# A change to a kernel

A Trainium2 kernel in Tile for eight cores. Each change is traced through the code before it is run; then its result is given, and at the end why.

## The inputs

From the reference program:

~~~python
kernel_name = 'mk_xattn_seq_d2_seqx_r8_ee323d'
~~~

The reference program's inputs, by name, type and shape, before any split over the cores:

~~~text
x: bfloat16 [16, 56, 128]
ctx_768: bfloat16 [16, 1500, 96]
L0_xattn_w_qkv: bfloat16 [128, 384]
L0_xattn_b_qkv: bfloat16 [384]
L0_xattn_w_so: bfloat16 [128, 128]
L0_xattn_b_so: bfloat16 [128]
L0_xattn_w_q: bfloat16 [128, 128]
L0_xattn_b_q: bfloat16 [128]
L0_xattn_w_k: bfloat16 [96, 128]
L0_xattn_b_k: bfloat16 [128]
L0_xattn_w_v: bfloat16 [96, 128]
L0_xattn_b_v: bfloat16 [128]
L0_xattn_w_co: bfloat16 [128, 128]
L0_xattn_b_co: bfloat16 [128]
L0_xattn_w1: bfloat16 [128, 512]
L0_xattn_b1: bfloat16 [512]
L0_xattn_w2: bfloat16 [512, 512]
L0_xattn_b2: bfloat16 [512]
L0_xattn_w3: bfloat16 [512, 128]
L0_xattn_b3: bfloat16 [128]
L0_xattn_ln_g: bfloat16 [128]
L0_xattn_ln_b: bfloat16 [128]
L1_xattn_Wq: bfloat16 [128, 1024]
L1_xattn_Wk: bfloat16 [96, 1024]
L1_xattn_Wv: bfloat16 [96, 1024]
L1_xattn_Wo: bfloat16 [1024, 128]
L1_xattn_bo: bfloat16 [128]
L1_xattn_gamma: bfloat16 [128]
L1_xattn_beta: bfloat16 [128]
~~~

## The kernel

This version passes the check below.

~~~python
import numpy as np
import concourse.bass as bass
import concourse.tile as tile
from concourse import mybir
from concourse.masks import make_identity
BF = mybir.dt.bfloat16
F32 = mybir.dt.float32
ALU = mybir.AluOpType
AX = mybir.AxisListType
ACT = mybir.ActivationFunctionType
ET = mybir.EngineType
NT, TK = 12, 125
NQ = 56
EPS = 1e-5
ALL = slice(0, 128)
def input_shard_spec():
    return {
        "x": (("core_a", "core_b", "hbm"), None, None),
        "ctx_768": (("core_a", "core_b", "hbm"), None, None),
    }
class K:
    pass
def load_all(tc, ins, pool, k):
    nc = tc.nc
    g = lambda n: ins["L0_xattn_" + n]
    h = lambda n: ins["L1_xattn_" + n]
    def t(name, shape, dt=BF):
        tt = pool.tile(shape, dt, name=name)
        setattr(k, name, tt)
        return tt
    def col(v):
        return v[:].rearrange("(p o) -> p o", o=1)
    def bc(v):
        return v[:].rearrange("(o n) -> o n", o=1).to_broadcast((128, 128))
    sp, ac, gp = nc.sync, nc.scalar, nc.gpsimd
    t("xt", [128, 128])
    nc.vector.memset(k.xt[:], 0.0)
    t("ident", [128, 128])
    make_identity(nc, k.ident[:])
    for b in range(2):
        sp.dma_start(out=k.xt[64 * b:64 * b + NQ, :], in_=ins["x"][b])
    t("wqkv", [128, 384])
    ac.dma_start(out=k.wqkv[:], in_=g("w_qkv")[:])
    t("bqkv", [128, 3])
    sp.dma_start(out=k.bqkv[:], in_=g("b_qkv")[:].rearrange("(c p) -> p c", p=128))
    m = np.zeros((128, 12), np.float32)
    for p in range(128):
        m[p, (p // 8) % 4] = 1.0 / np.sqrt(8.0)
        m[p, 4 + (p // 8) % 8] = 1.0 / np.sqrt(8.0)
    mtab = nc.inline_tensor(m, name="mask_tab")
    t("masks", [128, 12], F32)
    gp.dma_start(out=k.masks[:], in_=mtab[:])
    t("ctx", [TK, 2, NT, 97])
    def ldctx(b, eng):
        eng.dma_start(out=k.ctx[:, b, :, 0:96], in_=ins["ctx_768"][b].rearrange("(p t) c -> p t c", t=NT))
    ldctx(0, ac)
    t("wk", [96, 128])
    sp.dma_start(out=k.wk[:], in_=g("w_k")[:])
    t("wv", [96, 128])
    sp.dma_start(out=k.wv[:], in_=g("w_v")[:])
    t("wso", [128, 128])
    ac.dma_start(out=k.wso[:], in_=g("w_so")[:])
    t("cols", [128, 7])
    cs = [g("ln_g"), g("ln_b"), g("b_q"), g("b_k"), g("b_v"), h("gamma"), h("beta")]
    order = [3, 0, 1, 2, 4, 5, 6]
    for i in order[:4]:
        sp.dma_start(out=k.cols[:, i:i + 1], in_=col(cs[i]))
    t("wq", [128, 128])
    sp.dma_start(out=k.wq[:], in_=g("w_q")[:])
    t("bso_bc", [128, 128])
    gp.dma_start(out=k.bso_bc[:], in_=bc(g("b_so")))
    for n, v in (("lng_bc", g("ln_g")), ("lnb_bc", g("ln_b")), ("bco_bc", g("b_co"))):
        t(n, [128, 128])
        gp.dma_start(out=getattr(k, n)[:], in_=bc(v))
    ldctx(1, sp)
    t("Wq", [128, 1024])
    sp.dma_start(out=k.Wq[:], in_=h("Wq")[:])
    t("Wk", [96, 1024])
    sp.dma_start(out=k.Wk[:], in_=h("Wk")[:])
    t("wco", [128, 128])
    sp.dma_start(out=k.wco[:], in_=g("w_co")[:])
    for i in order[4:]:
        sp.dma_start(out=k.cols[:, i:i + 1], in_=col(cs[i]))
    t("w1", [128, 512])
    sp.dma_start(out=k.w1[:], in_=g("w1")[:])
    t("b12", [128, 2, 4])
    sp.dma_start(out=k.b12[:, 0, :], in_=g("b1")[:].rearrange("(p c) -> p c", c=4))
    sp.dma_start(out=k.b12[:, 1, :], in_=g("b2")[:].rearrange("(p c) -> p c", c=4))
    t("w2", [128, 4, 512])
    sp.dma_start(out=k.w2[:], in_=g("w2")[:].rearrange("(p c) n -> p c n", c=4))
    t("w3", [128, 4, 128])
    sp.dma_start(out=k.w3[:], in_=g("w3")[:].rearrange("(p c) n -> p c n", c=4))
    t("Wv", [96, 1024])
    sp.dma_start(out=k.Wv[:], in_=h("Wv")[:])
    t("Wo", [64, 16, 128])
    sp.dma_start(out=k.Wo[:], in_=h("Wo")[:].rearrange("(h d) n -> d h n", d=64))
    for n, v in (("b3_bc", g("b3")), ("bo_bc", h("bo"))):
        t(n, [128, 128])
        sp.dma_start(out=getattr(k, n)[:], in_=bc(v))
def init_small(tc, pool, k):
    nc = tc.nc
    gp = nc.gpsimd
    def z(name, shape, dt=BF, val=0.0):
        tt = pool.tile(shape, dt, name=name)
        setattr(k, name, tt)
        gp.memset(tt[:], val)
        return tt
    z("half", [128, 1], F32, -0.5)
    z("recs", [128, 64], F32, 1.0)
    z("va", [128, 16, 18])
    for b in range(2):
        gp.memset(k.va[64 * b:64 * b + NQ, :, 9 * b + 8:9 * b + 9], 1.0)
    z("saT", [128, 2, 64])
    k.vx = pool.tile([TK, 2, NT, 8, 17], BF, name="vx")
    gp.memset(k.vx[:, 0, :, :, 16:17], 1.0)
    k.P0 = []
    for i in range(4):
        tt = pool.tile([128, 16, 64], BF, name="P0_%d" % i)
        gp.memset(tt[:, :, NQ:64], 1.0)
        k.P0.append(tt)
    k.P1 = [pool.tile([128, 896], BF, name="P1_%d" % i) for i in range(4)]
    gp.memset(k.vx[:, 1, :, :, 16:17], 1.0)
    gp.memset(k.ctx[:, :, :, 96:97], 1.0)
def init_late(tc, pool, k):
    nc = tc.nc
    gp = nc.gpsimd
    def z(name, shape, dt=BF, val=0.0):
        tt = pool.tile(shape, dt, name=name)
        setattr(k, name, tt)
        gp.memset(tt[:], val)
        return tt
    k.lnb_co = pool.tile([128, 128], F32, name="lnb_co")
    gp.tensor_tensor(out=k.lnb_co[:], in0=k.lnb_bc[:], in1=k.bco_bc[:], op=ALU.add)
    z("mine", [128, 128])
    for b in range(2):
        z("TT%d" % b, [128, 2, 128])
        z("n2_%d" % b, [128, 128])
        z("n4_%d" % b, [128, 128])
        z("h2T%d" % b, [128, 4, 128])
        z("UT%d" % b, [96, 18, 64])
    k.par = pool.tile([128, 2], F32, name="par")
    k.lnb_3 = pool.tile([128, 128], F32, name="lnb_3")
def stats(tc, P, k, src, sl, nm):
    nc = tc.nc
    st = P.w.tile([128, 6], F32, name="st" + nm)
    nc.vector.bn_stats(out=st[sl, :], in_=src)
    mv = P.w.tile([128, 2], F32, name="mv" + nm)
    nc.vector.bn_aggr(out=mv[sl, :], in_=st[sl, :])
    ve = P.w.tile([128, 1], F32, name="ve" + nm)
    nc.gpsimd.tensor_scalar(out=ve[sl, :], in0=mv[sl, 1:2], scalar1=EPS, scalar2=None, op0=ALU.add)
    rs = P.w.tile([128, 1], F32, name="rs" + nm)
    nc.gpsimd.tensor_tensor(out=rs[sl, :], in0=ve[sl, :], in1=k.half[sl, :], op=ALU.pow)
    return mv, rs
def normed(tc, dst, src, mv, rs, sl):
    tc.nc.vector.tensor_scalar(out=dst[sl, :], in0=src, scalar1=mv[sl, 0:1], scalar2=rs[sl, 0:1],
                               op0=ALU.subtract, op1=ALU.mult)
def prep_ctxT(tc, P, k, b, eng):
    nc = tc.nc
    for t0 in (0, 6):
        ps = P.m.tile([128, 1024], BF, name="mps")
        for i in range(6):
            nc.tensor.transpose(out=ps[0:96, i * 128:i * 128 + TK], in_=k.ctx[:, b, t0 + i, 0:96],
                                identity=k.ident[0:TK, 0:TK])
        src = ps[0:96, 0:768].rearrange("p (t x) -> p t x", x=128)[:, :, 0:TK]
        dst = k.ctxT[0:96, b, t0:t0 + 6, :]
        if eng is nc.scalar:
            eng.copy(out=dst, in_=src)
        else:
            eng.tensor_copy(out=dst, in_=src)
        yield
def prep_k(tc, P, k, b, pool, nm, act):
    nc = tc.nc
    for i in range(3):
        ps = pool.tile([128, 512], F32, name=nm)
        nc.tensor.matmul(out=ps[:, 0:500], lhsT=k.wk[:],
                         rhs=k.ctxT[0:96, b, 4 * i:4 * i + 4, :].rearrange("p t n -> p (t n)"), start=True, stop=True)
        dst = k.kcT[:, b, 4 * i:4 * i + 4, :].rearrange("p t n -> p (t n)")
        if act:
            nc.scalar.activation(out=dst, in_=ps[:, 0:500], func=ACT.Identity, bias=k.cols32[:, 0:1])
        else:
            nc.vector.tensor_scalar(out=dst, in0=ps[:, 0:500], scalar1=k.cols[:, 3:4], scalar2=None, op0=ALU.add)
        yield
def prep_v(tc, P, k, b, pool, nm, act):
    nc = tc.nc
    for i in range(3):
        ps = pool.tile([128, 512], F32, name=nm)
        for j in range(4):
            nc.tensor.matmul(out=ps[0:TK, j * 128:(j + 1) * 128], lhsT=k.ctxT[0:96, b, 4 * i + j, :], rhs=k.wv[:],
                             start=(j == 0), stop=True, skip_group_check=True)
        dst = k.vx[:, b, 4 * i:4 * i + 4, :, 0:16]
        src = ps[0:TK, :].rearrange("p (t c e) -> p t c e", t=4, c=8)
        if act:
            nc.scalar.copy(out=dst, in_=src)
        else:
            nc.vector.tensor_copy(out=dst, in_=src)
        yield
def prep_G1(tc, P, k, pool):
    nc = tc.nc
    WqT = pool.tile([128, 8, 128], BF, name="WqT")
    WkT = pool.tile([128, 8, 96], BF, name="WkT")
    ps = P.m.tile([128, 1024], BF, name="mps")
    for j in range(8):
        nc.tensor.transpose(out=ps[:, j * 128:(j + 1) * 128], in_=k.Wq[:, j * 128:(j + 1) * 128], identity=k.ident[:])
    nc.vector.tensor_copy(out=WqT[:].rearrange("p j n -> p (j n)"), in_=ps[:])
    yield
    ps = P.m.tile([128, 1024], BF, name="mps")
    for j in range(8):
        nc.tensor.transpose(out=ps[:, j * 128:j * 128 + 96], in_=k.Wk[:, j * 128:(j + 1) * 128],
                            identity=k.ident[0:96, 0:96])
    nc.vector.tensor_copy(out=WkT[:], in_=ps[:].rearrange("p (j n) -> p j n", n=128)[:, :, 0:96])
    yield
    k.G1 = pool.tile([128, 2, 8, 96], BF, name="G1")
    for half in range(2):
        pp = [P.m.tile([128, 512], F32, name="mps") for _ in range(2)]
        for jj in range(4):
            j = half * 4 + jj
            for par in range(2):
                nc.tensor.matmul(out=pp[par][:, jj * 96:(jj + 1) * 96], lhsT=WqT[64 * par:64 * par + 64, j, :],
                                 rhs=WkT[64 * par:64 * par + 64, j, :], start=(jj == 0), stop=True,
                                 skip_group_check=True)
        for par in range(2):
            nc.vector.tensor_copy(out=k.G1[:, par, half * 4:half * 4 + 4, :].rearrange("p j n -> p (j n)"),
                                  in_=pp[par][:, 0:384])
        yield
def prep_M1(tc, P, k, pool):
    nc = tc.nc
    WvT = pool.tile([64, 16, 96], BF, name="WvT")
    for half in range(2):
        ps = P.m.tile([128, 1024], BF, name="mps")
        for hh in range(8):
            h = half * 8 + hh
            nc.tensor.transpose(out=ps[0:64, hh * 128:hh * 128 + 96], in_=k.Wv[:, h * 64:(h + 1) * 64],
                                identity=k.ident[0:96, 0:96])
        nc.vector.tensor_copy(out=WvT[:, half * 8:half * 8 + 8, :],
                              in_=ps[0:64, :].rearrange("p (j n) -> p j n", n=128)[:, :, 0:96])
        yield
    k.M1 = pool.tile([96, 16, 128], BF, name="M1")
    for q in range(4):
        ps = P.m.tile([128, 512], F32, name="mps")
        for hh in range(4):
            h = q * 4 + hh
            nc.tensor.matmul(out=ps[0:96, hh * 128:(hh + 1) * 128], lhsT=WvT[:, h, :], rhs=k.Wo[:, h, :],
                             start=(hh == 0), stop=True, skip_group_check=True)
        nc.vector.tensor_scalar(out=k.M1[:, q * 4:q * 4 + 4, :].rearrange("p j n -> p (j n)"), in0=ps[0:96, :],
                                scalar1=0.125, scalar2=None, op0=ALU.mult)
        yield
def prep_wco(tc, P, k, pool):
    nc = tc.nc
    k.wcop = pool.tile([128, 2, 128], BF, name="wcop")
    for par in range(2):
        nc.gpsimd.tensor_scalar(out=k.wcop[:, par, :], in0=k.wco[:], scalar1=k.par[:, par:par + 1], scalar2=None,
                                op0=ALU.mult)
    nc.gpsimd.tensor_tensor(out=k.lnb_3[:], in0=k.lnb_bc[:], in1=k.b3_bc[:], op=ALU.add)
def self_attn(tc, P, k, truemax, bg):
    nc = tc.nc
    w, sc, mp = P.w, P.sc, P.m
    def step(n=1):
        for _ in range(n):
            next(bg, None)
    ps = mp.tile([128, 1024], BF, name="mps")
    nc.tensor.transpose(out=ps[:, 0:128], in_=k.xt[:], identity=k.ident[:])
    xT = w.tile([128, 128], BF, name="xT")
    nc.vector.tensor_copy(out=xT[:], in_=ps[:, 0:128])
    pq = mp.tile([128, 512], F32, name="mps")
    for i in range(2):
        nc.tensor.matmul(out=pq[:, i * 128:(i + 1) * 128], lhsT=k.wqkv[:, i * 128:(i + 1) * 128], rhs=xT[:],
                         start=(i == 0), stop=True, skip_group_check=True)
    pv = mp.tile([128, 512], F32, name="mps")
    nc.tensor.matmul(out=pv[:, 0:128], lhsT=xT[:], rhs=k.wqkv[:, 256:384], start=True, stop=True)
    kT = w.tile([128, 128], BF, name="kT")
    nc.vector.tensor_scalar(out=kT[:], in0=pq[:, 128:256], scalar1=k.bqkv[:, 1:2], scalar2=None, op0=ALU.add)
    qbd = w.tile([128, 4, 128], BF, name="qbd")
    nc.vector.scalar_tensor_tensor(
        out=qbd[:], in0=pq[:, 0:128].unsqueeze(1).to_broadcast((128, 4, 128)), scalar=k.bqkv[:, 0:1],
        in1=k.masks[:, 0:4].unsqueeze(2).to_broadcast((128, 4, 128)), op0=ALU.add, op1=ALU.mult)
    for b in range(2):
        rows = slice(64 * b, 64 * b + NQ)
        nc.vector.tensor_copy(out=k.va[rows, :, 9 * b:9 * b + 8],
                              in_=pv[rows, 0:128].rearrange("p (h d) -> p h d", d=8))
    Pe = w.tile([128, 4, 4, NQ], BF, name="Pe")
    if not truemax:
        for gp in range(2):
            s = sc.tile([128, 2, 512], F32, name="scps")
            for gi in range(2):
                g = gp * 2 + gi
                r = slice(32 * g, 32 * g + 32)
                for b in range(2):
                    nc.tensor.matmul(
                        out=s[64 * b:64 * b + 64, gi, 0:256].rearrange("p (j q) -> p j q", j=4),
                        lhsT=kT[r, 64 * b:64 * b + 64], rhs=qbd[r, :, 64 * b:64 * b + 64], start=True, stop=True)
            nc.scalar.activation(out=Pe[:, 2 * gp:2 * gp + 2, :, :],
                                 in_=s[:, :, 0:256].rearrange("p g (j q) -> p g j q", j=4)[:, :, :, 0:NQ],
                                 func=ACT.Exp)
    else:
        nc.vector.memset(Pe[:], 0.0)
        for gp in range(2):
            s = sc.tile([128, 2, 512], F32, name="scps")
            for gi in range(2):
                g = gp * 2 + gi
                r = slice(32 * g, 32 * g + 32)
                for b in range(2):
                    for j in range(4):
                        nc.tensor.matmul(out=s[64 * b:64 * b + 64, gi, j * NQ:(j + 1) * NQ],
                                         lhsT=qbd[r, j, 64 * b:64 * b + 64], rhs=kT[r, 64 * b:64 * b + NQ],
                                         start=(j == 0), stop=True, skip_group_check=True)
            sv = s[:, :, 0:4 * NQ].rearrange("p g (j q) -> p g j q", j=4)
            mx = w.tile([128, 2, 4], F32, name="samx")
            nc.vector.tensor_reduce(out=mx[:], in_=sv, axis=AX.X, op=ALU.max)
            sd = w.tile([128, 2, 4, NQ], F32, name="sasd")
            nc.vector.tensor_tensor(out=sd[:], in0=sv, in1=mx[:].unsqueeze(3).to_broadcast((128, 2, 4, NQ)),
                                    op=ALU.subtract)
            pn = w.tile([128, 2, 4, NQ], BF, name="sapn")
            nc.scalar.activation(out=pn[:], in_=sd[:], func=ACT.Exp)
            pt = mp.tile([128, 1024], BF, name="mps")
            for gi in range(2):
                for j in range(4):
                    for b in range(2):
                        rows = slice(64 * b, 64 * b + NQ)
                        c0 = (gi * 4 + j) * 64
                        nc.tensor.transpose(out=pt[rows, c0:c0 + NQ], in_=pn[rows, gi, j, :],
                                            identity=k.ident[rows, 64 * b:64 * b + NQ])
            for b in range(2):
                rows = slice(64 * b, 64 * b + NQ)
                nc.vector.tensor_copy(out=Pe[rows, 2 * gp:2 * gp + 2, :, :],
                                      in_=pt[rows, 0:512].rearrange("p (g j q) -> p g j q", g=2, j=4)[:, :, :, 0:NQ])
    step(2)
    po = mp.tile([128, 512], F32, name="mps")
    for hh in range(16):
        nc.tensor.matmul(out=po[0:NQ, hh * 18:(hh + 1) * 18], lhsT=Pe[:, hh // 4, hh % 4, :], rhs=k.va[:, hh, :],
                         start=(hh == 0), stop=True, skip_group_check=True)
    pov = po[0:NQ, 0:288].rearrange("p (h b e) -> p h b e", b=2, e=9)
    rec = k.recs[0:NQ, 0:32].rearrange("p (h b) -> p h b", b=2)
    nc.vector.reciprocal(out=rec, in_=pov[:, :, :, 8])
    sa = w.tile([NQ, 2, 16, 8], BF, name="sa")
    nc.vector.tensor_tensor(
        out=sa[:], in0=pov[:, :, :, 0:8].rearrange("p h b d -> p b h d"),
        in1=rec.rearrange("p h b -> p b h").unsqueeze(3).to_broadcast((NQ, 2, 16, 8)), op=ALU.mult)
    step(2)
    ps = mp.tile([128, 1024], BF, name="mps")
    for b in range(2):
        nc.tensor.transpose(out=ps[:, 64 * b:64 * b + NQ], in_=sa[:, b, :, :].rearrange("p h d -> p (h d)"),
                            identity=k.ident[0:NQ, 0:NQ])
    nc.vector.tensor_scalar(out=k.saT[:, :, 0:NQ], in0=ps[:, 0:128].rearrange("p (b q) -> p b q", b=2)[:, :, 0:NQ],
                            scalar1=k.bqkv[:, 2:3], scalar2=None, op0=ALU.add)
    step(1)
    po = mp.tile([128, 512], F32, name="mps")
    nc.tensor.matmul(out=po[:, 0:128], lhsT=k.saT[:].rearrange("p b q -> p (b q)"), rhs=k.wso[:], start=True, stop=True)
    hres = w.tile([128, 128], F32, name="hres1")
    nc.vector.tensor_tensor(out=hres[:], in0=po[:, 0:128], in1=k.xb[:], op=ALU.add)
    mv, rs = stats(tc, P, k, hres[:], ALL, "1")
    n1 = w.tile([128, 128], BF, name="n1")
    normed(tc, n1, hres[:], mv, rs, ALL)
    step(2)
    ps = mp.tile([128, 1024], BF, name="mps")
    nc.tensor.transpose(out=ps[:, 0:128], in_=n1[:], identity=k.ident[:])
    x1T = w.tile([128, 128], BF, name="x1T")
    nc.vector.tensor_scalar(out=x1T[:], in0=ps[:, 0:128], scalar1=k.cols[:, 0:1], scalar2=k.cols[:, 1:2],
                            op0=ALU.mult, op1=ALU.add)
    x1b = w.tile([128, 128], F32, name="x1b")
    nc.gpsimd.tensor_tensor(out=x1b[:], in0=n1[:], in1=k.lng_bc[:], op=ALU.mult)
    nc.gpsimd.tensor_tensor(out=x1b[:], in0=x1b[:], in1=k.lnb_co[:], op=ALU.add)
    step(20)
    pq = mp.tile([128, 512], F32, name="mps")
    nc.tensor.matmul(out=pq[:, 0:128], lhsT=k.wq[:], rhs=x1T[:], start=True, stop=True)
    qbs = []
    for b in range(2):
        qb = w.tile([128, 8, NQ], BF, name="q0bd%d" % b)
        nc.vector.scalar_tensor_tensor(
            out=qb[:], in0=pq[:, 64 * b:64 * b + NQ].unsqueeze(1).to_broadcast((128, 8, NQ)), scalar=k.cols[:, 2:3],
            in1=k.masks[:, 4:12].unsqueeze(2).to_broadcast((128, 8, NQ)), op0=ALU.add, op1=ALU.mult)
        qbs.append(qb)
    return x1b, qbs
class Attend0:
    layer = 0
    def __init__(self, tc, P, k, b, qb):
        self.__dict__.update(locals())
    def S(self, t):
        nc, k, b = self.tc.nc, self.k, self.b
        s = self.P.sc.tile([128, 2, 512], F32, name="scps")
        qf = self.qb[:].rearrange("p j q -> p (j q)")
        for hf in range(2):
            r = slice(64 * hf, 64 * hf + 64)
            nc.tensor.matmul(out=s[0:TK, hf, 0:448], lhsT=k.kcT[r, b, t, :], rhs=qf[r, :], start=True, stop=True)
        pt = k.P0[t % 4]
        nc.scalar.activation(out=pt[0:TK, :, 0:NQ].rearrange("p (f h) q -> p f h q", f=2),
                             in_=s[0:TK, :, 0:448].rearrange("p f (h q) -> p f h q", q=NQ), func=ACT.Exp)
    def acc_tiles(self):
        self.acc = [self.P.acc.tile([128, 512], F32, name="accps%d" % i) for i in range(2)]
    def AV(self, t):
        if t == 0:
            self.acc_tiles()
        for c in range(8):
            self.av(t, c, self.k.P0[t % 4][:, 2 * c:2 * c + 2, :].rearrange("p h q -> p (h q)"))
    def av(self, t, c, lhsT):
        nc, k = self.tc.nc, self.k
        for i, r in enumerate((slice(0, 64), slice(64, TK))):
            nc.tensor.matmul(out=self.acc[i][:, c * 17:(c + 1) * 17], lhsT=lhsT[r, :], rhs=k.vx[r, self.b, t, c, :],
                             start=(t == 0 and c == 0), stop=(t == NT - 1), skip_group_check=True)
    def slow(self):
        nc, k, w, P, b = self.tc.nc, self.k, self.P.w, self.P, self.b
        qs = w.tile([128, 8, 128], BF, name="qs")
        nc.vector.memset(qs[:], 0.0)
        for par in range(2):
            for half in range(2):
                pass
        qsh = w.tile([128, 16, 64], BF, name="qsh")
        nc.vector.memset(qsh[:], 0.0)
        for hf in range(2):
            r = slice(64 * hf, 64 * hf + 64)
            nc.vector.tensor_copy(out=qsh[r, 8 * hf:8 * hf + 8, 0:NQ], in_=self.qb[r, :, :])
        self.acc_tiles()
        for c in range(8):
            slow_chunk(self, c, lambda c: qsh[:, 2 * c:2 * c + 2, :].rearrange("p h q -> p (h q)"), k.kcT, 128)
    def post(self):
        tc, P, k, b = self.tc, self.P, self.k, self.b
        nc = tc.nc
        w, mp = P.w, P.m
        sl = slice(64 * b, 64 * b + NQ)
        c0 = w.tile([128, 8, 17], F32, name="c0")
        nc.vector.tensor_copy(out=c0[:].rearrange("p c e -> p (c e)"), in_=self.acc[0][:, 0:136])
        nc.vector.tensor_tensor(out=c0[:].rearrange("p c e -> p (c e)"), in0=self.acc[1][:, 0:136],
                                in1=c0[:].rearrange("p c e -> p (c e)"), op=ALU.add)
        rec = k.recs[:, 32 + 8 * b:40 + 8 * b]
        nc.vector.reciprocal(out=rec, in_=c0[:, :, 16])
        U = w.tile([128, 8, 16], BF, name="U0")
        nc.vector.tensor_tensor(out=U[:], in0=c0[:, :, 0:16], in1=rec.unsqueeze(2).to_broadcast((128, 8, 16)),
                                op=ALU.mult)
        yield
        yield
        ps = mp.tile([128, 1024], BF, name="mps")
        nc.tensor.transpose(out=ps[:, 0:128], in_=U[:].rearrange("p c e -> p (c e)"), identity=k.ident[:])
        TT = getattr(k, "TT%d" % b)
        nc.vector.tensor_scalar(out=TT[:, :, 64 * b:64 * b + NQ],
                                in0=ps[:, 0:128].rearrange("p (a q) -> p a q", a=2)[:, :, 0:NQ],
                                scalar1=k.cols[:, 4:5], scalar2=None, op0=ALU.add)
        yield
        po = mp.tile([128, 512], F32, name="mps")
        for par in range(2):
            nc.tensor.matmul(out=po[:, 0:128], lhsT=TT[:, par, :], rhs=k.wcop[:, par, :], start=(par == 0),
                             stop=(par == 1))
        h2 = w.tile([128, 128], F32, name="h2")
        nc.vector.tensor_tensor(out=h2[sl, :], in0=po[sl, 0:128], in1=self.x1b[sl, :], op=ALU.add)
        mv, rs = stats(tc, P, k, h2[sl, :], sl, "2")
        n2 = getattr(k, "n2_%d" % b)
        normed(tc, n2, h2[sl, :], mv, rs, sl)
        yield
        yield
        yield
        x2b = w.tile([128, 128], F32, name="x2b")
        nc.gpsimd.tensor_tensor(out=x2b[sl, :], in0=n2[sl, :], in1=k.lng_bc[sl, :], op=ALU.mult)
        nc.gpsimd.tensor_tensor(out=x2b[sl, :], in0=x2b[sl, :], in1=k.lnb_3[sl, :], op=ALU.add)
        def tr(n, g, bb, nm):
            ps = mp.tile([128, 1024], BF, name="mps")
            nc.tensor.transpose(out=ps[:, 0:128], in_=n[:], identity=k.ident[:])
            xT = w.tile([128, NQ], BF, name=nm)
            nc.vector.tensor_scalar(out=xT[:], in0=ps[:, 64 * b:64 * b + NQ], scalar1=k.cols[:, g:g + 1],
                                    scalar2=k.cols[:, bb:bb + 1], op0=ALU.mult, op1=ALU.add)
            return xT
        x2T = tr(n2, 0, 1, "x2T")
        yield
        w1v = k.w1[:].rearrange("p (n c) -> p c n", c=4)
        w2v = k.w2[:].rearrange("p a (n c) -> p a c n", c=4)
        def ff(li, mms):
            ph = mp.tile([128, 512], F32, name="mps")
            nc.tensor.matmul(out=ph[:, 0:4 * NQ].rearrange("p (c q) -> p c q", c=4), lhsT=k.ident[:],
                             rhs=k.b12[:, li, :].unsqueeze(2).to_broadcast((128, 4, NQ)), start=True, stop=False,
                             skip_group_check=True)
            for c in range(4):
                mms(ph[:, c * NQ:(c + 1) * NQ], c)
            return ph
        def m1(o, c):
            nc.tensor.matmul(out=o, lhsT=w1v[:, c, :], rhs=x2T[:], start=False, stop=True, skip_group_check=True)
        ph = ff(0, m1)
        h1T = w.tile([128, 4, NQ], BF, name="h1T")
        nc.vector.tensor_scalar(out=h1T[:].rearrange("p c q -> p (c q)"), in0=ph[:, 0:4 * NQ], scalar1=0.0,
                                scalar2=None, op0=ALU.max)
        yield
        def m2(o, c):
            for kc in range(4):
                nc.tensor.matmul(out=o, lhsT=w2v[:, kc, c, :], rhs=h1T[:, kc, :], start=False, stop=(kc == 3),
                                 skip_group_check=True)
        ph = ff(1, m2)
        h2T = getattr(k, "h2T%d" % b)
        nc.vector.tensor_scalar(out=h2T[:, :, 64 * b:64 * b + NQ],
                                in0=ph[:, 0:4 * NQ].rearrange("p (c q) -> p c q", c=4), scalar1=0.0, scalar2=None,
                                op0=ALU.max)
        yield
        po = mp.tile([128, 512], F32, name="mps")
        for kc in range(4):
            nc.tensor.matmul(out=po[:, 0:128], lhsT=h2T[:, kc, :], rhs=k.w3[:, kc, :], start=(kc == 0), stop=(kc == 3))
        h3 = w.tile([128, 128], F32, name="h3")
        nc.vector.tensor_tensor(out=h3[sl, :], in0=po[sl, 0:128], in1=x2b[sl, :], op=ALU.add)
        mv, rs = stats(tc, P, k, h3[sl, :], sl, "3")
        x3 = w.tile([128, 128], F32, name="x3")
        normed(tc, x3, h3[sl, :], mv, rs, sl)
        nc.vector.tensor_tensor(out=x3[sl, :], in0=x3[sl, :], in1=k.lng_bc[sl, :], op=ALU.mult)
        nc.vector.tensor_tensor(out=x3[sl, :], in0=x3[sl, :], in1=k.lnb_bc[sl, :], op=ALU.add)
        mv, rs = stats(tc, P, k, x3[sl, :], sl, "4")
        n4 = getattr(k, "n4_%d" % b)
        normed(tc, n4, x3[sl, :], mv, rs, sl)
        self.x3b = w.tile([128, 128], F32, name="x3b")
        nc.gpsimd.tensor_tensor(out=self.x3b[sl, :], in0=x3[sl, :], in1=k.bo_bc[sl, :], op=ALU.add)
        yield
        yield
        yield
        yield
        yield
        hT = tr(n4, 5, 6, "hT")
        yield
        self.qp = w.tile([96, 896], BF, name="qp1")
        for hf in range(2):
            ps = mp.tile([128, 512], F32, name="mps")
            for hh in range(8):
                h = hf * 8 + hh
                nc.tensor.matmul(out=ps[0:96, hh * NQ:(hh + 1) * NQ], lhsT=k.G1[:, h % 2, h // 2, :], rhs=hT[:],
                                 start=(hh == 0), stop=True, skip_group_check=True)
            nc.vector.tensor_copy(out=self.qp[:, hf * 448:(hf + 1) * 448], in_=ps[0:96, 0:448])
            yield
def slow_chunk(at, c, lhs, kT, kd):
    nc, k, w, P, b = at.tc.nc, at.k, at.P.w, at.P, at.b
    ss = []
    mx = w.tile([128, 3], F32, name="mx")
    for i, nk in enumerate((2, 1)):
        s = P.sc.tile([128, 2, 512], F32, name="scps")
        for u in range(nk):
            t0 = (2 * i + u) * 4
            nc.tensor.matmul(out=s[:, u, 0:500], lhsT=lhs(c), rhs=kT[0:kd, b, t0:t0 + 4, :].rearrange("p t n -> p (t n)"),
                             start=True, stop=True)
        nc.vector.tensor_reduce(out=mx[:, i:i + 1], in_=s[:, 0:nk, 0:500], axis=AX.XY, op=ALU.max)
        ss.append(s)
    nc.vector.tensor_reduce(out=mx[:, 2:3], in_=mx[:, 0:2], axis=AX.X, op=ALU.max, negate=True)
    pn = w.tile([128, 3, 500], BF, name="pn")
    nc.scalar.activation(out=pn[:, 0:2, :], in_=ss[0][:, :, 0:500], func=ACT.Exp, bias=mx[:, 2:3])
    nc.scalar.activation(out=pn[:, 2, :], in_=ss[1][:, 0, 0:500], func=ACT.Exp, bias=mx[:, 2:3])
    pnf = pn[:].rearrange("p a n -> p (a n)")
    for t0 in (0, 6):
        tp = P.m.tile([128, 1024], BF, name="mps")
        for i in range(6):
            t = t0 + i
            nc.tensor.transpose(out=tp[0:TK, i * 128:(i + 1) * 128], in_=pnf[:, t * TK:(t + 1) * TK], identity=k.ident[:])
        pt = w.tile([128, 768], BF, name="pslow")
        nc.vector.tensor_copy(out=pt[0:TK, :], in_=tp[0:TK, 0:768])
        for i in range(6):
            at.av(t0 + i, c, pt[:, i * 128:(i + 1) * 128])
class Attend1(Attend0):
    layer = 1
    def S(self, t):
        nc, k, b = self.tc.nc, self.k, self.b
        s = self.P.sc.tile([128, 2, 512], F32, name="scps")
        for hf in range(2):
            nc.tensor.matmul(out=s[0:TK, hf, 0:448], lhsT=k.ctxT[0:96, b, t, :],
                             rhs=self.qp[:, hf * 448:(hf + 1) * 448], start=True, stop=True)
        nc.scalar.activation(out=k.P1[t % 4][0:TK, :].rearrange("p (f n) -> p f n", f=2), in_=s[0:TK, :, 0:448],
                             func=ACT.Exp)
    def AV(self, t):
        if t == 0:
            self.acc_tiles()
        for c in range(7):
            self.av(t, c, self.k.P1[t % 4][:, c * 128:(c + 1) * 128])
    def av(self, t, c, lhsT):
        col = (c % 4) * 97
        self.tc.nc.tensor.matmul(out=self.acc[c // 4][:, col:col + 97], lhsT=lhsT[0:TK, :],
                                 rhs=self.k.ctx[:, self.b, t, :],
                                 start=(t == 0 and c % 4 == 0), stop=(t == NT - 1), skip_group_check=True)
    def slow(self):
        self.acc_tiles()
        for c in range(7):
            slow_chunk(self, c, lambda c: self.qp[:, c * 128:(c + 1) * 128], self.k.ctxT, 96)
    def post(self):
        tc, P, k, b = self.tc, self.P, self.k, self.b
        nc = tc.nc
        w, mp = P.w, P.m
        sl = slice(64 * b, 64 * b + NQ)
        U = w.tile([128, 7, 96], BF, name="U1")
        for bk, n in ((0, 4), (1, 3)):
            a = self.acc[bk][:, 0:97 * n].rearrange("p (c e) -> p c e", e=97)
            c0 = 4 * bk
            rec = k.recs[:, 48 + 7 * b + c0:48 + 7 * b + c0 + n]
            nc.vector.reciprocal(out=rec, in_=a[:, :, 96])
            nc.vector.tensor_tensor(out=U[:, c0:c0 + n, :], in0=a[:, :, 0:96],
                                    in1=rec.unsqueeze(2).to_broadcast((128, n, 96)), op=ALU.mult)
        yield
        yield
        ps = mp.tile([128, 1024], BF, name="mps")
        for c in range(7):
            nc.tensor.transpose(out=ps[0:96, c * 128:(c + 1) * 128], in_=U[:, c, :], identity=k.ident[:])
        UT = getattr(k, "UT%d" % b)
        nc.vector.tensor_copy(out=UT[:, 1:17, 0:NQ], in_=ps[0:96, 0:896].rearrange("p (h q) -> p h q", q=NQ))
        yield
        utf = UT[:].rearrange("p h q -> p (h q)")
        po = mp.tile([128, 512], F32, name="mps")
        for h in range(16):
            c0 = (h + 1 - b) * 64
            nc.tensor.matmul(out=po[:, 0:128], lhsT=utf[:, c0:c0 + 128], rhs=k.M1[:, h, :], start=(h == 0),
                             stop=(h == 15))
        nc.vector.tensor_tensor(out=k.mine[sl, :], in0=po[sl, 0:128], in1=self.x3b[sl, :], op=ALU.add)
        yield
def chain(*gens):
    for g in gens:
        for _ in g:
            yield
def drain(g):
    for _ in g:
        pass
def pipeline(tc, P, k, pool, truemax, first=True):
    nc = tc.nc
    if first:
        k.ctxT = pool.tile([96, 2, NT, TK], BF, name="ctxT")
        k.kcT = pool.tile([128, 2, NT, TK], BF, name="kcT")
        k.cols32 = pool.tile([128, 1], F32, name="cols32")
        nc.vector.tensor_copy(out=k.cols32[:], in_=k.cols[:, 3:4])
        k.xb = pool.tile([128, 128], F32, name="xb")
        nc.gpsimd.tensor_tensor(out=k.xb[:], in0=k.xt[:], in1=k.bso_bc[:], op=ALU.add)
        nc.vector.tensor_reduce(out=k.par[:, 0:1], in_=k.masks[:, 4:12].rearrange("p (c a) -> p a c", a=2)[:, 0:1, :],
                                axis=AX.XY, op=ALU.add)
        nc.vector.tensor_reduce(out=k.par[:, 1:2], in_=k.masks[:, 4:12].rearrange("p (c a) -> p a c", a=2)[:, 1:2, :],
                                axis=AX.XY, op=ALU.add)
        nc.vector.tensor_scalar(out=k.par[:], in0=k.par[:], scalar1=float(np.sqrt(8.0)), scalar2=None, op0=ALU.mult)
        bg = chain(prep_ctxT(tc, P, k, 0, nc.scalar), prep_k(tc, P, k, 0, P.m, "mps", True),
                   prep_v(tc, P, k, 0, P.m, "mps", True))
    else:
        bg = iter(())
    x1b, qbs = self_attn(tc, P, k, truemax, bg)
    drain(bg)
    a0 = [Attend0(tc, P, k, b, qbs[b]) for b in range(2)]
    a1 = [Attend1(tc, P, k, b, None) for b in range(2)]
    for a in a0:
        a.x1b = x1b
    def link(b):
        a1[b].qp, a1[b].x3b = a0[b].qp, a0[b].x3b
    if truemax:
        for b in range(2):
            a0[b].slow()
            drain(a0[b].post())
            link(b)
            a1[b].slow()
            drain(a1[b].post())
        return
    prep_wco(tc, P, k, pool)
    jobs = [
        chain(prep_ctxT(tc, P, k, 1, nc.vector), prep_k(tc, P, k, 1, P.m, "mps", False),
              prep_v(tc, P, k, 1, P.m, "mps", False), prep_G1(tc, P, k, pool)),
    ]
    tiles = [(a, t) for a in (a0[0], a0[1], a1[0], a1[1]) for t in range(NT)]
    n = len(tiles)
    for i in range(n + 2):
        if i < n:
            a, t = tiles[i]
            if a.layer == 1 and t == 0:
                for j in jobs:
                    drain(j)
                jobs = []
                link(a.b)
            if a is a0[1] and t == 0:
                drain(jobs[0])
            a.S(t)
        if i >= 2:
            a, t = tiles[i - 2]
            a.AV(t)
            if t == NT - 1:
                jobs.append(a.post())
                if a is a0[0]:
                    jobs.append(prep_M1(tc, P, k, pool))
        for j in jobs[:2]:
            next(j, None)
    for j in jobs:
        drain(j)
TRUEMAX = False
def kernel(tc, ins, outs):
    nc = tc.nc
    k, P = K(), K()
    with tc.sbuf_pool(name="const", bufs=1) as cp, tc.sbuf_pool(name="work", bufs=2) as wp, \
            tc.psum_pool(name="sc", bufs=2) as scp, tc.psum_pool(name="acc", bufs=1) as accp, \
            tc.psum_pool(name="mp", bufs=2) as mpp:
        P.w, P.sc, P.acc, P.m = wp, scp, accp, mpp
        every = cp.tile([128, 8, 128], BF, name="every")
        with tc.manual_schedule(engines={ET.PE, ET.Activation, ET.DVE, ET.Pool, ET.SP}):
            load_all(tc, ins, cp, k)
            init_small(tc, cp, k)
            init_late(tc, cp, k)
            pipeline(tc, P, k, cp, False)
            if TRUEMAX:
                pipeline(tc, P, k, cp, True, first=False)
        with tc.collective(replica_groups=[list(range(8))], shared_outs=[every[:]], sems=1) as cc:
            (recv,) = cc.sems
            cc.remote_dma_broadcast_einops(every[:], k.mine[:], remote_sem=recv, repeat="R p f -> S p R f")
            cc.wait_inc(recv, 16, acquire=[every[:]])
        for b in range(2):
            nc.sync.dma_start(out=outs[0][:].rearrange("(r b) q d -> b q r d", b=2)[b],
                              in_=every[64 * b:64 * b + NQ, :, :])
~~~

## The check

Each version is built for the chip and then run in the instruction-level simulator with its race detector on. The run must end, and the outputs must be finite and agree with the reference within bounds. A version can fail by a data race, a semaphore race, a deadlock, NaN or inf, wrong values, a read of memory that it has not written, or a refusal by the build. The simulator fills memory that was never written with NaN and refuses most reads of bytes that still belong to an earlier tile. Tile gives a tile its slot at its first write; tiles of one tag take their slots in the order in which the code first writes them, while other ready work may be reordered; a deadlock over slots is found when the kernel is built.

## Change 1, to the kernel above

~~~diff
--- before.py
+++ after.py
@@ -37,33 +37,33 @@
     nc.vector.memset(k.xt[:], 0.0)
     t("ident", [128, 128])
     make_identity(nc, k.ident[:])
-    for b in range(2):
-        sp.dma_start(out=k.xt[64 * b:64 * b + NQ, :], in_=ins["x"][b])
     t("wqkv", [128, 384])
     ac.dma_start(out=k.wqkv[:], in_=g("w_qkv")[:])
-    t("bqkv", [128, 3])
-    sp.dma_start(out=k.bqkv[:], in_=g("b_qkv")[:].rearrange("(c p) -> p c", p=128))
+    sp.dma_start(out=k.xt[:].rearrange("(b q) d -> b q d", b=2)[:, 0:NQ, :], in_=ins["x"][:])
     m = np.zeros((128, 12), np.float32)
     for p in range(128):
         m[p, (p // 8) % 4] = 1.0 / np.sqrt(8.0)
         m[p, 4 + (p // 8) % 8] = 1.0 / np.sqrt(8.0)
     mtab = nc.inline_tensor(m, name="mask_tab")
     t("masks", [128, 12], F32)
-    gp.dma_start(out=k.masks[:], in_=mtab[:])
+    sp.dma_start(out=k.masks[:], in_=mtab[:])
+    t("bqkv", [128, 3])
+    sp.dma_start(out=k.bqkv[:], in_=g("b_qkv")[:].rearrange("(c p) -> p c", p=128))
     t("ctx", [TK, 2, NT, 97])
     def ldctx(b, eng):
         eng.dma_start(out=k.ctx[:, b, :, 0:96], in_=ins["ctx_768"][b].rearrange("(p t) c -> p t c", t=NT))
-    ldctx(0, ac)
+    ldctx(0, sp)
     t("wk", [96, 128])
     sp.dma_start(out=k.wk[:], in_=g("w_k")[:])
+    t("cols", [128, 7])
+    cs = [g("ln_g"), g("ln_b"), g("b_q"), g("b_k"), g("b_v"), h("gamma"), h("beta")]
+    order = [3, 0, 1, 2, 4, 5, 6]
+    sp.dma_start(out=k.cols[:, 3:4], in_=col(cs[3]))
     t("wv", [96, 128])
     sp.dma_start(out=k.wv[:], in_=g("w_v")[:])
     t("wso", [128, 128])
-    ac.dma_start(out=k.wso[:], in_=g("w_so")[:])
-    t("cols", [128, 7])
-    cs = [g("ln_g"), g("ln_b"), g("b_q"), g("b_k"), g("b_v"), h("gamma"), h("beta")]
-    order = [3, 0, 1, 2, 4, 5, 6]
-    for i in order[:4]:
+    sp.dma_start(out=k.wso[:], in_=g("w_so")[:])
+    for i in order[1:4]:
         sp.dma_start(out=k.cols[:, i:i + 1], in_=col(cs[i]))
     t("wq", [128, 128])
     sp.dma_start(out=k.wq[:], in_=g("w_q")[:])
@@ -97,20 +97,27 @@
     for n, v in (("b3_bc", g("b3")), ("bo_bc", h("bo"))):
         t(n, [128, 128])
         sp.dma_start(out=getattr(k, n)[:], in_=bc(v))
-def init_small(tc, pool, k):
-    nc = tc.nc
-    gp = nc.gpsimd
-    def z(name, shape, dt=BF, val=0.0):
+def init(tc, pool, k):
+    nc = tc.nc
+    gp, dv = nc.gpsimd, nc.vector
+    def z(eng, name, shape, dt=BF, val=0.0):
         tt = pool.tile(shape, dt, name=name)
         setattr(k, name, tt)
-        gp.memset(tt[:], val)
+        eng.memset(tt[:], val)
         return tt
-    z("half", [128, 1], F32, -0.5)
-    z("recs", [128, 64], F32, 1.0)
-    z("va", [128, 16, 18])
+    z(dv, "va", [128, 16, 18])
     for b in range(2):
-        gp.memset(k.va[64 * b:64 * b + NQ, :, 9 * b + 8:9 * b + 9], 1.0)
-    z("saT", [128, 2, 64])
+        dv.memset(k.va[64 * b:64 * b + NQ, :, 9 * b + 8:9 * b + 9], 1.0)
+    z(dv, "saT", [128, 2, 64])
+    z(dv, "half", [128, 1], F32, -0.5)
+    z(dv, "recs", [128, 64], F32, 1.0)
+    z(dv, "mine", [128, 128])
+    for b in range(2):
+        z(dv, "TT%d" % b, [128, 2, 128])
+        z(dv, "n2_%d" % b, [128, 128])
+        z(dv, "n4_%d" % b, [128, 128])
+        z(dv, "h2T%d" % b, [128, 4, 128])
+        z(dv, "UT%d" % b, [96, 18, 64])
     k.vx = pool.tile([TK, 2, NT, 8, 17], BF, name="vx")
     gp.memset(k.vx[:, 0, :, :, 16:17], 1.0)
     k.P0 = []
@@ -120,26 +127,9 @@
         k.P0.append(tt)
     k.P1 = [pool.tile([128, 896], BF, name="P1_%d" % i) for i in range(4)]
     gp.memset(k.vx[:, 1, :, :, 16:17], 1.0)
-    gp.memset(k.ctx[:, :, :, 96:97], 1.0)
-def init_late(tc, pool, k):
-    nc = tc.nc
-    gp = nc.gpsimd
-    def z(name, shape, dt=BF, val=0.0):
-        tt = pool.tile(shape, dt, name=name)
-        setattr(k, name, tt)
-        gp.memset(tt[:], val)
-        return tt
-    k.lnb_co = pool.tile([128, 128], F32, name="lnb_co")
-    gp.tensor_tensor(out=k.lnb_co[:], in0=k.lnb_bc[:], in1=k.bco_bc[:], op=ALU.add)
-    z("mine", [128, 128])
-    for b in range(2):
-        z("TT%d" % b, [128, 2, 128])
-        z("n2_%d" % b, [128, 128])
-        z("n4_%d" % b, [128, 128])
-        z("h2T%d" % b, [128, 4, 128])
-        z("UT%d" % b, [96, 18, 64])
     k.par = pool.tile([128, 2], F32, name="par")
     k.lnb_3 = pool.tile([128, 128], F32, name="lnb_3")
+    k.lnb_co = pool.tile([128, 128], F32, name="lnb_co")
 def stats(tc, P, k, src, sl, nm):
     nc = tc.nc
     st = P.w.tile([128, 6], F32, name="st" + nm)
@@ -269,10 +259,12 @@
     nc.tensor.matmul(out=pv[:, 0:128], lhsT=xT[:], rhs=k.wqkv[:, 256:384], start=True, stop=True)
     kT = w.tile([128, 128], BF, name="kT")
     nc.vector.tensor_scalar(out=kT[:], in0=pq[:, 128:256], scalar1=k.bqkv[:, 1:2], scalar2=None, op0=ALU.add)
-    qbd = w.tile([128, 4, 128], BF, name="qbd")
-    nc.vector.scalar_tensor_tensor(
-        out=qbd[:], in0=pq[:, 0:128].unsqueeze(1).to_broadcast((128, 4, 128)), scalar=k.bqkv[:, 0:1],
-        in1=k.masks[:, 0:4].unsqueeze(2).to_broadcast((128, 4, 128)), op0=ALU.add, op1=ALU.mult)
+    qbd = w.tile([128, 2, 4, NQ], BF, name="qbd")
+    for b in range(2):
+        nc.vector.scalar_tensor_tensor(
+            out=qbd[:, b], in0=pq[:, 64 * b:64 * b + NQ].unsqueeze(1).to_broadcast((128, 4, NQ)),
+            scalar=k.bqkv[:, 0:1], in1=k.masks[:, 0:4].unsqueeze(2).to_broadcast((128, 4, NQ)), op0=ALU.add,
+            op1=ALU.mult)
     for b in range(2):
         rows = slice(64 * b, 64 * b + NQ)
         nc.vector.tensor_copy(out=k.va[rows, :, 9 * b:9 * b + 8],
@@ -286,13 +278,15 @@
                 r = slice(32 * g, 32 * g + 32)
                 for b in range(2):
                     nc.tensor.matmul(
-                        out=s[64 * b:64 * b + 64, gi, 0:256].rearrange("p (j q) -> p j q", j=4),
-                        lhsT=kT[r, 64 * b:64 * b + 64], rhs=qbd[r, :, 64 * b:64 * b + 64], start=True, stop=True)
-            nc.scalar.activation(out=Pe[:, 2 * gp:2 * gp + 2, :, :],
-                                 in_=s[:, :, 0:256].rearrange("p g (j q) -> p g j q", j=4)[:, :, :, 0:NQ],
-                                 func=ACT.Exp)
+                        out=s[64 * b:64 * b + 64, gi, 0:4 * NQ], lhsT=kT[r, 64 * b:64 * b + 64],
+                        rhs=qbd[r, b].rearrange("p j q -> p (j q)"), start=True, stop=True)
+            nc.scalar.activation(out=Pe[:, 2 * gp:2 * gp + 2, :, :].rearrange("p g j q -> p g (j q)"),
+                                 in_=s[:, :, 0:4 * NQ], func=ACT.Exp)
     else:
         nc.vector.memset(Pe[:], 0.0)
+        qz = w.tile([128, 2, 4, 64], BF, name="qz")
+        nc.vector.memset(qz[:], 0.0)
+        nc.vector.tensor_copy(out=qz[:, :, :, 0:NQ], in_=qbd[:])
         for gp in range(2):
             s = sc.tile([128, 2, 512], F32, name="scps")
             for gi in range(2):
@@ -301,7 +295,7 @@
                 for b in range(2):
                     for j in range(4):
                         nc.tensor.matmul(out=s[64 * b:64 * b + 64, gi, j * NQ:(j + 1) * NQ],
-                                         lhsT=qbd[r, j, 64 * b:64 * b + 64], rhs=kT[r, 64 * b:64 * b + NQ],
+                                         lhsT=qz[r, b, j, :], rhs=kT[r, 64 * b:64 * b + NQ],
                                          start=(j == 0), stop=True, skip_group_check=True)
             sv = s[:, :, 0:4 * NQ].rearrange("p g (j q) -> p g j q", j=4)
             mx = w.tile([128, 2, 4], F32, name="samx")
@@ -323,7 +317,7 @@
                 rows = slice(64 * b, 64 * b + NQ)
                 nc.vector.tensor_copy(out=Pe[rows, 2 * gp:2 * gp + 2, :, :],
                                       in_=pt[rows, 0:512].rearrange("p (g j q) -> p g j q", g=2, j=4)[:, :, :, 0:NQ])
-    step(2)
+    step(1)
     po = mp.tile([128, 512], F32, name="mps")
     for hh in range(16):
         nc.tensor.matmul(out=po[0:NQ, hh * 18:(hh + 1) * 18], lhsT=Pe[:, hh // 4, hh % 4, :], rhs=k.va[:, hh, :],
@@ -335,14 +329,14 @@
     nc.vector.tensor_tensor(
         out=sa[:], in0=pov[:, :, :, 0:8].rearrange("p h b d -> p b h d"),
         in1=rec.rearrange("p h b -> p b h").unsqueeze(3).to_broadcast((NQ, 2, 16, 8)), op=ALU.mult)
-    step(2)
+    step(1)
     ps = mp.tile([128, 1024], BF, name="mps")
     for b in range(2):
         nc.tensor.transpose(out=ps[:, 64 * b:64 * b + NQ], in_=sa[:, b, :, :].rearrange("p h d -> p (h d)"),
                             identity=k.ident[0:NQ, 0:NQ])
     nc.vector.tensor_scalar(out=k.saT[:, :, 0:NQ], in0=ps[:, 0:128].rearrange("p (b q) -> p b q", b=2)[:, :, 0:NQ],
                             scalar1=k.bqkv[:, 2:3], scalar2=None, op0=ALU.add)
-    step(1)
+    step(2)
     po = mp.tile([128, 512], F32, name="mps")
     nc.tensor.matmul(out=po[:, 0:128], lhsT=k.saT[:].rearrange("p b q -> p (b q)"), rhs=k.wso[:], start=True, stop=True)
     hres = w.tile([128, 128], F32, name="hres1")
@@ -350,7 +344,7 @@
     mv, rs = stats(tc, P, k, hres[:], ALL, "1")
     n1 = w.tile([128, 128], BF, name="n1")
     normed(tc, n1, hres[:], mv, rs, ALL)
-    step(2)
+    step(3)
     ps = mp.tile([128, 1024], BF, name="mps")
     nc.tensor.transpose(out=ps[:, 0:128], in_=n1[:], identity=k.ident[:])
     x1T = w.tile([128, 128], BF, name="x1T")
@@ -385,7 +379,8 @@
         nc.scalar.activation(out=pt[0:TK, :, 0:NQ].rearrange("p (f h) q -> p f h q", f=2),
                              in_=s[0:TK, :, 0:448].rearrange("p f (h q) -> p f h q", q=NQ), func=ACT.Exp)
     def acc_tiles(self):
-        self.acc = [self.P.acc.tile([128, 512], F32, name="accps%d" % i) for i in range(2)]
+        self.acc = [self.P.acc.tile([128, 512], F32, name="accps%d" % i)
+                    for i in (range(2) if self.layer else (self.b,))]
     def AV(self, t):
         if t == 0:
             self.acc_tiles()
@@ -393,16 +388,10 @@
             self.av(t, c, self.k.P0[t % 4][:, 2 * c:2 * c + 2, :].rearrange("p h q -> p (h q)"))
     def av(self, t, c, lhsT):
         nc, k = self.tc.nc, self.k
-        for i, r in enumerate((slice(0, 64), slice(64, TK))):
-            nc.tensor.matmul(out=self.acc[i][:, c * 17:(c + 1) * 17], lhsT=lhsT[r, :], rhs=k.vx[r, self.b, t, c, :],
-                             start=(t == 0 and c == 0), stop=(t == NT - 1), skip_group_check=True)
+        nc.tensor.matmul(out=self.acc[0][:, c * 17:(c + 1) * 17], lhsT=lhsT[0:TK, :], rhs=k.vx[:, self.b, t, c, :],
+                         start=(t == 0 and c == 0), stop=(t == NT - 1), skip_group_check=True)
     def slow(self):
         nc, k, w, P, b = self.tc.nc, self.k, self.P.w, self.P, self.b
-        qs = w.tile([128, 8, 128], BF, name="qs")
-        nc.vector.memset(qs[:], 0.0)
-        for par in range(2):
-            for half in range(2):
-                pass
         qsh = w.tile([128, 16, 64], BF, name="qsh")
         nc.vector.memset(qsh[:], 0.0)
         for hf in range(2):
@@ -416,10 +405,7 @@
         nc = tc.nc
         w, mp = P.w, P.m
         sl = slice(64 * b, 64 * b + NQ)
-        c0 = w.tile([128, 8, 17], F32, name="c0")
-        nc.vector.tensor_copy(out=c0[:].rearrange("p c e -> p (c e)"), in_=self.acc[0][:, 0:136])
-        nc.vector.tensor_tensor(out=c0[:].rearrange("p c e -> p (c e)"), in0=self.acc[1][:, 0:136],
-                                in1=c0[:].rearrange("p c e -> p (c e)"), op=ALU.add)
+        c0 = self.acc[0][:, 0:136].rearrange("p (c e) -> p c e", e=17)
         rec = k.recs[:, 32 + 8 * b:40 + 8 * b]
         nc.vector.reciprocal(out=rec, in_=c0[:, :, 16])
         U = w.tile([128, 8, 16], BF, name="U0")
@@ -443,9 +429,8 @@
         mv, rs = stats(tc, P, k, h2[sl, :], sl, "2")
         n2 = getattr(k, "n2_%d" % b)
         normed(tc, n2, h2[sl, :], mv, rs, sl)
-        yield
-        yield
-        yield
+        for _ in range(5):
+            yield
         x2b = w.tile([128, 128], F32, name="x2b")
         nc.gpsimd.tensor_tensor(out=x2b[sl, :], in0=n2[sl, :], in1=k.lng_bc[sl, :], op=ALU.mult)
         nc.gpsimd.tensor_tensor(out=x2b[sl, :], in0=x2b[sl, :], in1=k.lnb_3[sl, :], op=ALU.add)
@@ -492,19 +477,17 @@
         nc.vector.tensor_tensor(out=h3[sl, :], in0=po[sl, 0:128], in1=x2b[sl, :], op=ALU.add)
         mv, rs = stats(tc, P, k, h3[sl, :], sl, "3")
         x3 = w.tile([128, 128], F32, name="x3")
-        normed(tc, x3, h3[sl, :], mv, rs, sl)
-        nc.vector.tensor_tensor(out=x3[sl, :], in0=x3[sl, :], in1=k.lng_bc[sl, :], op=ALU.mult)
-        nc.vector.tensor_tensor(out=x3[sl, :], in0=x3[sl, :], in1=k.lnb_bc[sl, :], op=ALU.add)
+        nc.vector.scalar_tensor_tensor(out=h3[sl, :], in0=h3[sl, :], scalar=mv[sl, 0:1], in1=k.lng_bc[sl, :],
+                                       op0=ALU.subtract, op1=ALU.mult)
+        nc.vector.scalar_tensor_tensor(out=x3[sl, :], in0=h3[sl, :], scalar=rs[sl, 0:1], in1=k.lnb_bc[sl, :],
+                                       op0=ALU.mult, op1=ALU.add)
         mv, rs = stats(tc, P, k, x3[sl, :], sl, "4")
         n4 = getattr(k, "n4_%d" % b)
         normed(tc, n4, x3[sl, :], mv, rs, sl)
         self.x3b = w.tile([128, 128], F32, name="x3b")
         nc.gpsimd.tensor_tensor(out=self.x3b[sl, :], in0=x3[sl, :], in1=k.bo_bc[sl, :], op=ALU.add)
-        yield
-        yield
-        yield
-        yield
-        yield
+        for _ in range(9):
+            yield
         hT = tr(n4, 5, 6, "hT")
         yield
         self.qp = w.tile([96, 896], BF, name="qp1")
@@ -609,6 +592,7 @@
         k.kcT = pool.tile([128, 2, NT, TK], BF, name="kcT")
         k.cols32 = pool.tile([128, 1], F32, name="cols32")
         nc.vector.tensor_copy(out=k.cols32[:], in_=k.cols[:, 3:4])
+        nc.gpsimd.tensor_tensor(out=k.lnb_co[:], in0=k.lnb_bc[:], in1=k.bco_bc[:], op=ALU.add)
         k.xb = pool.tile([128, 128], F32, name="xb")
         nc.gpsimd.tensor_tensor(out=k.xb[:], in0=k.xt[:], in1=k.bso_bc[:], op=ALU.add)
         nc.vector.tensor_reduce(out=k.par[:, 0:1], in_=k.masks[:, 4:12].rearrange("p (c a) -> p a c", a=2)[:, 0:1, :],
@@ -636,35 +620,48 @@
             a1[b].slow()
             drain(a1[b].post())
         return
+    nc.gpsimd.memset(k.ctx[:, :, :, 96:97], 1.0)
     prep_wco(tc, P, k, pool)
-    jobs = [
-        chain(prep_ctxT(tc, P, k, 1, nc.vector), prep_k(tc, P, k, 1, P.m, "mps", False),
-              prep_v(tc, P, k, 1, P.m, "mps", False), prep_G1(tc, P, k, pool)),
-    ]
+    prep_b = chain(prep_ctxT(tc, P, k, 1, nc.vector), prep_k(tc, P, k, 1, P.m, "mps", False),
+                   prep_v(tc, P, k, 1, P.m, "mps", False))
+    bgs = [prep_b, prep_G1(tc, P, k, pool)]
+    posts = []
+    def advance(gens):
+        while gens:
+            try:
+                next(gens[0])
+                return True
+            except StopIteration:
+                gens.pop(0)
+        return False
     tiles = [(a, t) for a in (a0[0], a0[1], a1[0], a1[1]) for t in range(NT)]
     n = len(tiles)
     for i in range(n + 2):
         if i < n:
             a, t = tiles[i]
             if a.layer == 1 and t == 0:
-                for j in jobs:
-                    drain(j)
-                jobs = []
+                while advance(posts):
+                    advance(bgs)
                 link(a.b)
             if a is a0[1] and t == 0:
-                drain(jobs[0])
+                drain(prep_b)
             a.S(t)
+            advance(posts)
         if i >= 2:
             a, t = tiles[i - 2]
             a.AV(t)
             if t == NT - 1:
-                jobs.append(a.post())
+                if a.layer == 1:
+                    while advance(bgs):
+                        pass
+                posts.append(a.post())
                 if a is a0[0]:
-                    jobs.append(prep_M1(tc, P, k, pool))
-        for j in jobs[:2]:
-            next(j, None)
-    for j in jobs:
-        drain(j)
+                    bgs.append(prep_M1(tc, P, k, pool))
+            advance(posts)
+        if i % 2 or i < NT:
+            advance(bgs)
+    while advance(posts):
+        pass
 TRUEMAX = False
 def kernel(tc, ins, outs):
     nc = tc.nc
@@ -676,8 +673,7 @@
         every = cp.tile([128, 8, 128], BF, name="every")
         with tc.manual_schedule(engines={ET.PE, ET.Activation, ET.DVE, ET.Pool, ET.SP}):
             load_all(tc, ins, cp, k)
-            init_small(tc, cp, k)
-            init_late(tc, cp, k)
+            init(tc, cp, k)
             pipeline(tc, P, k, cp, False)
             if TRUEMAX:
                 pipeline(tc, P, k, cp, True, first=False)
~~~

### Trace

1. Hunks in order.
   - Loads: the two `xt` DMAs become one on SP, through a split partition view. `masks`, `ctx` half 0 and `wso` move to SP. `cols` column 3 loads earlier.
   - `init_small` and `init_late` merge into `init`. The zero fills move from Pool to DVE. The `lnb_co` add and the `ctx` ones column move into `pipeline`.
   - `qbd` becomes `[128, 2, 4, NQ]`; score columns shrink from 256 to 224. `qz` exists only under `truemax`.
   - `step` counts change to 1, 1, 2, 3, 20.
   - Layer 0 accumulators: one bank each, `accps0` for b=0 and `accps1` for b=1, contracting over 125 rows at once.
   - `post` reads PSUM directly; the layer norm "3" is fused; yield counts change.
   - The driver becomes `bgs`, `posts` and `advance`.

2. The `xt` load: `k.xt[:].rearrange("(b q) d -> b q d", b=2)[:, 0:NQ, :]` against `ins["x"][:]`. Both shapes are [2, 56, 128] and both are bf16, so there is no cast. Flat, row (b, q) is partition 64b+q, the same bytes as the removed loop. Does the partition stay in dim 0? No: dim 0 steps 64 partitions and dim 1 steps one partition. The Trainium skill's DMA rules say that an SBUF-side pattern whose non-leading dim steps whole partitions builds and runs but mis-addresses on the chip, with later steps applied inside dim 0's partition. By that reading 56 × 256 = 14336 bytes land in partitions 0 and 64, past the 256-byte row. By the flat reading the data are right. No printed line shows which reading the simulator takes, so this stays open as the main risk.

3. Other loads. `masks` is F32 from an F32 table, legal on SP. `cols` is allocated before its column 3 load, and `order[1:4]` covers 0, 1, 2. `order[4:]` still loads 4, 5, 6 later, so all seven columns are written.

4. Initial fills. `va` is zeroed, then its ones are set at partition starts 0 and 64. `saT`, `half`, `recs`, `mine`, `TT`, `n2`, `n4`, `h2T` and `UT` are all filled in `init`, before `pipeline`. `par`, `lnb_3` and `lnb_co` are only allocated there. `lnb_co` is written by the moved `nc.gpsimd.tensor_tensor` before `self_attn` reads it for `x1b`. `par` and `lnb_3` keep their writers. Every name exists before its first read.

5. The `ctx` ones column: `nc.gpsimd.memset(k.ctx[:, :, :, 96:97], 1.0)` now follows `self_attn`. Who reads column 96 earlier? `prep_ctxT` takes `0:96` only, and layer 1's `av` reads all 97 columns no earlier than i=26. A conservative dependency would make the memset wait for the `ctx` loads and b=0 transposes, all coded earlier, so no cycle arises with `prep_wco` behind it on Pool.

6. Self-attention scores. For b=1, `pq[:, 64:120]` broadcast to [128, 4, 56] fills `qbd[:, 1]`. The rhs is 32 × 224 contiguous, and the output is 64 partitions × 224 fp32, 896 bytes of a bank. The two b write different quadrants, and g=0 and g=1 go to different banks through `gi`. The Exp reads `0:4 * NQ`, all written. Keys 56..63 give finite values against zero rows of `va`. The layout of `Pe` is unchanged.

7. Layer 0 AV. lhsT is `[0:TK]`, 125 × 128, and rhs is 125 × 17. The pads of `P0` (56..63) are 1.0, and Exp writes 0..55. `start` at t=0, c=0 clears the bits of the bank over all four quadrants, so c=1..7 at t=0 overwrite and later trips add. Does anything else open a group in that bank? b=0 alone owns `accps0` and b=1 alone owns `accps1`, so no. Columns end at 136.

8. `post` on PSUM: the reciprocal reads `c0[:, :, 16]`, and the multiply has one PSUM input and an SBUF broadcast, which VectorE may take. Pad rows sum to 1500, so their reciprocal is finite.

9. The fused norm: (h3 − mean)·g, then ·rstd + beta, equals the old result. The old mean feeds the in-place update before h3 changes. Operands start at 0 or at 64 together.

10. Driver, first trips. `prep_b` yields 2+3+3 = 8 times and `prep_G1` 4 times. For i=0..11 `advance(bgs)` runs each time: i=0..7 run `prep_b`, i=8..11 run G1 in full. At i=12 `drain(prep_b)` finds it finished, before `a0[1].S(0)`. At i=13 `a0[0].AV(11)` runs, its post is appended and advanced, and its reads of `accps0` are coded. M1 is queued behind G1, which is popped. So `k.G1` exists before `post` uses it.

11. Middle trips. At i=24 all of `a0[0].post` is drained, so `link(0)` finds `qp` and `x3b`. Does `a1[0]` take `accps1` before `a0[1]` has been read? `a0[1].AV(11)` is at i=25; `posts` is empty then, so its post is appended and its first chunk, the two reads, is coded in the same trip. `a1[0].AV(0)` comes at i=26. At i=36 `a0[1].post` is drained and `link(1)` follows. At i=37 `bgs` is drained, so `k.M1` is complete, and `a1[0].post` codes its accumulator reads. `a1[1].AV(0)` is at i=38. Slots close in order.

12. Last trips: i=49 runs `a1[1].AV(11)` and appends its post; the closing `while advance(posts)` finishes it. No generator holds an `mps` tile over a yield: each copies out first, and G1's `pp` pair fits the two slots. PSUM is 4 + 2 + 2 = 8 banks. `qp1` and `x3b` have two tiles for two slots.

13. The `step` calls fall after `pq`, `pv`, `po` or `ps` has been read, so the two `mps` slots still rotate. The total of 28 exceeds the eight chunks available.

14. Weighing: the rewritten driver, accumulators and shapes all close. The riskiest new access is the `xt` destination of step 2. Under flat addressing, shape and rows match the removed loop exactly; under the chip's reading `xt` keeps zero rows and neighbouring tiles are overwritten, most likely showing as wrong values. The rule itself says such a transfer builds. With no other fault found, a pass is forecast by a modest margin, resting on flat partition addressing.

Verdict before the run: it passes the check (chance of passing: 60 in 100).

### Result

The version read memory that it had not written, or went out of bounds.

~~~text
concourse.bass_interp.WorkerFailure: Worker process crashed during simulation: 1 (exit code 1), 3 (exit code 1), 4 (exit code 1), 5 (exit code 1), 6 (exit code 1), 7 (exit code 1)
Worker 1 raised ValueError: xt_112: access pattern [[8192, 2], [1, 7168]] at element offset 0, with 2-byte elements, spans bytes [0, 14336) of each partition, counted from the tensor's first byte there, but the tensor's bytes there are [0, 256). On trn2 a run past the end does not wrap into the next partition: it lands on whatever is allocated after the tensor in the same one. Keep the access inside the tensor, or allocate one tensor that covers the whole range
(The other workers' errors are in this exception's `raised`, and on stderr.)
~~~

## Trying a fix

Step 2 of the trace already found this fault. The split view of `k.xt` steps 64 partitions in dim 0, printed as `[8192, 2]`, and runs 56 × 128 = 7168 elements inside one partition: 14336 bytes against the 256 that `xt_112` has. One load per batch keeps partitions in dim 0.

~~~diff
--- before.py
+++ after.py
@@ -40,5 +40,6 @@
     t("wqkv", [128, 384])
     ac.dma_start(out=k.wqkv[:], in_=g("w_qkv")[:])
-    sp.dma_start(out=k.xt[:].rearrange("(b q) d -> b q d", b=2)[:, 0:NQ, :], in_=ins["x"][:])
+    for b in range(2):
+        sp.dma_start(out=k.xt[64 * b:64 * b + NQ, :], in_=ins["x"][b])
     m = np.zeros((128, 12), np.float32)
     for p in range(128):
~~~

Each load now starts at partition 0 or 64 and writes 56 rows of 256 bytes, as in the version that passed, so the access stays inside `xt`. No other printed DMA splits the partitions of an SBUF tile. The crash may have hidden a fault in the new driver, the one-bank accumulators or the moved memset of `ctx`; the trace closed those orders and slots, so a pass is likely. Chance of passing: 84 in 100.

The patched version passed the check.

The pass confirms that the merged load was the one fault the check met; the patched version was not run on a chip. The patch cures that fault: each load keeps its partitions in dim 0. It gives up the single `xt` transfer, so two DMAs are issued, but keeps them on SP, coded after the `wqkv` load. No other printed load needs the same mending. The other hunks passed together, and none was tested alone.

## Why change 1 failed

The deciding rule stands in the message and in the Trainium skill's page on DMA: an SBUF-side pattern takes its partition from dim 0 alone, and later steps stay inside that partition's row. Before the change, `k.xt[64 * b:64 * b + NQ, :]` put the 56 partitions in dim 0 and left only the row's own elements to the later dim. A chip would be harmed by the merged form: by that page the bytes past each row land in whatever follows `xt` in partitions 0 and 64, while the other rows of `xt` keep the memset's zeros.

The trace in hindsight. Step 2 computed the failing access and cited the rule that decides it. It then wrote, truly as far as the printed check goes, "No printed line shows which reading the simulator takes, so this stays open". But the rule describes the chip that the version is built for, so it should have decided the forecast. Step 14 is the false step that decided the forecast: it rested the pass on "flat partition addressing", against the rule already cited. It weighted this with "such a transfer builds", but building was not the question, since the refusal came in simulation, and it expected "wrong values" as the symptom.

Step 6's "Keys 56..63 give finite values against zero rows of `va`" holds, and the pass of the patched version bears out steps 7, 10 and 11 on the accumulators and the driver. Step 13 is off by one: the steps add to 1 + 1 + 2 + 3 + 20 = 27, not 28, still above the eight chunks.

To carry over. For an SBUF-side DMA pattern, above all one made by a rearrange that splits the partition axis, write out the [step, count] pairs: a dim after the first that steps whole partitions stays in dim 0's partition and runs past the row there. A destination walked through a shape register is exempt.
